# A change to a kernel

A Trainium2 kernel in raw Bass. Each change is traced through the code before it is run; then its result is given, and at the end why.

## The inputs

The reference program's inputs, by name, type and shape:

~~~text
x: float32 [256, 512]
src: int32 [8192]
dst: int32 [8192]
L0_gnn_W: float32 [512, 512]
L0_gnn_b: float32 [512]
L0_gnn_diffusion_weights: float32 [4]
L0_mix_w_qkv: float32 [1536, 512]
L0_mix_w_out: float32 [512, 512]
L0_mix_gamma: float32 [512]
L0_ffn_w_gating: float32 [512, 16]
L0_ffn_w1: float32 [16, 512, 64]
L0_ffn_w2: float32 [16, 64, 512]
L1_gnn_W1: float32 [512, 512]
L1_gnn_a_src1: float32 [8, 64]
L1_gnn_a_dst1: float32 [8, 64]
L1_gnn_b1: float32 [512]
L1_gnn_g1: float32 [512]
L1_gnn_beta1: float32 [512]
L1_gnn_W2: float32 [512, 512]
L1_gnn_a_src2: float32 [1, 512]
L1_gnn_a_dst2: float32 [1, 512]
L1_gnn_b2: float32 [512]
L1_gnn_g2: float32 [512]
L1_gnn_beta2: float32 [512]
L1_mix_W_qkv: float32 [512, 1536]
L1_mix_W_out: float32 [512, 512]
L1_mix_b_out: float32 [512]
L1_ffn_Wr: float32 [512, 8]
L1_ffn_br: float32 [8]
L1_ffn_W1: float32 [8, 512, 64]
L1_ffn_b1: float32 [8, 64]
L1_ffn_W2: float32 [8, 64, 512]
L1_ffn_b2: float32 [8, 512]
~~~

## The kernel

This version passes the check below. Parts that the changes do not touch are left out, as marked.

~~~python
import concourse.bass as bass
from concourse import mybir
from contextlib import ExitStack
def gps_two_layers(nc, A, out):
    f32, bf16, f32r = mybir.dt.float32, mybir.dt.bfloat16, mybir.dt.float32r
    i32, u32 = mybir.dt.int32, mybir.dt.uint32
    ALU, ACT, AX = mybir.AluOpType, mybir.ActivationFunctionType, mybir.AxisListType
    P = 128
    N, D = A["x"].shape
    T = N // P
    C = D // P
    EDGES = A["src"].shape[0]
    ET = EDGES // P
    H, HD = 8, 64
    STEPS = A["diffusion"].shape[0] - 1
    EXPERTS = (16, 8)
    FF = 64
    CAP0 = max(min(N, int(N * 2 * 2.0 / EXPERTS[0])), 4)
    CAP1 = max(1, -int(-1.25 * N * 2 // EXPERTS[1]))
# ... lines 20 to 26 left out
    with ctx:
        def sb(name, shape, dt=f32):
            return ctx.enter_context(nc.sbuf_tensor(name, shape, dt))
        def sem(name):
            return ctx.enter_context(nc.semaphore(name))
        UNIT, RAWS = 2 * D, 18
# ... lines 33 to 44 left out
        class Weight:
# ... lines 46 to 54 left out
            def low(self, c):
# ... lines 56 to 62 left out
        w_gate = sb("w_gate", [P, C, EXPERTS[0]])
        w_router = sb("w_router", [P, C, EXPERTS[1]])
        row_names = ["b_gnn0", "gamma0", "b1", "g1", "beta1", "b2", "g2", "beta2", "b_out1"]
        rows = sb("rows", [P, len(row_names), D])
        row = {n: rows[:, i, :] for i, n in enumerate(row_names)}
# ... lines 68 to 82 stand in the diff
        minus_half = sb("minus_half", [P, T])
        edges = sb("edges", [P, 2, ET])
        turn = sb("turn", [P, ET])
        radix = sb("radix", [P, ET])
        xa = sb("xa", [P, T, D])
        xb = sb("xb", [P, T, D])
        xn = sb("xn", [P, T, D])
        xT = sb("xT", [P, C, N])
        q = sb("q", [P, T, D])
        v = sb("v", [P, T, D])
        with nc.sbuf_tensor("xT_lo", [P, C, N], f32r) as xT_lo:
            pass
        ek = sb("ek", [P, T, D])
# ... lines 96 to 102 left out
        hr = sb("hr", [P, T, D])
# ... lines 104 to 106 left out
        both_hi = sb("both_hi", [P, 2, T * D], f32r)
        both_lo = sb("both_lo", [P, 2, T * D], f32r)
        high = [b[:, i, t * D:(t + 1) * D] for b in (both_hi, both_lo) for i in range(2) for t in range(T)]
# ... lines 110 to 114 left out
        x_rows = sb("x_rows", [P, T, D])
        b_down1 = x_rows[0:EXPERTS[1], 0, :]
# ... lines 117 to 124 left out
        hx = sb("hx", [P, T, H, HD + 1])
        h2 = ek
        g_a = hr
        g_b = x_rows
        x1g = xn
# ... lines 130 to 140 stand in the diff
        junk = [g[:, :, :].rearrange("p t (a n) -> p (t a) n", a=2) for g in (g_a, g_b)]
        attblk = sb("attblk", [P, C, 2 * H])
        stats = sb("stats", [P, T, 6])
        mv = sb("mv", [P, T, 2])
        veps = sb("veps", [P, T])
# ... lines 146 to 154 left out
        E0 = EXPERTS[0]
# ... lines 156 to 168 left out
        bank = [ctx.enter_context(nc.psum_tensor(f"bank{i}", [P, 512], f32)) for i in range(8)]
        x_in, edges_in, small_in, b_down_in = [sem("x_in0"), sem("x_in1")], sem("edges_in"), sem("small_in"), sem("b_down_in")
        raw_in = [sem(f"raw_in{i}") for i in range(RAWS)]
        b_down_ready = sem("b_down_ready")
        selectors_ready = sem("selectors_ready")
        consts, iota_ready, iota_bf_ready = sem("consts"), sem("iota_ready"), sem("iota_bf_ready")
        var_ready, rstd_ready, xn_ready = sem("var_ready"), sem("rstd_ready"), sem("xn_ready")
        xT_full, xT_ready = sem("xT_full"), [sem("xT_ready0"), sem("xT_ready1")]
        k_full, kmax_ready, ekT_ready, ek_full, ek_ready = (sem(n) for n in
            ["k_full", "kmax_ready", "ekT_ready", "ek_full", "ek_ready"])
        q_full, q_shifted, q_exp, q_ready, qT_full, qT_ready = (sem(n) for n in
            ["q_full", "q_shifted", "q_exp", "q_ready", "qT_full", "qT_ready"])
        v_full, v_ready, ctx_full, ctx_ready = (sem(n) for n in
            ["v_full", "v_ready", "ctx_full", "ctx_ready"])
        yT_full, yT_ready, o_full, mix_ready = (sem(n) for n in
            ["yT_full", "yT_ready", "o_full", "mix_ready"])
        onehot_used, turn_ready, steps_ready = sem("onehot_used"), sem("turn_ready"), sem("steps_ready")
        onehot_ready, sums_full, countT_ready, count_full, linked_ready, count_ready = (sem(n) for n in
            ["onehot_ready", "sums_full", "countT_ready", "count_full", "linked_ready", "count_ready"])
        h_full, hr_ready, walk_rounded, walk_ready, twice_full = (sem(n) for n in
            ["h_full", "hr_ready", "walk_rounded", "walk_ready", "twice_full"])
        inner_made, inner_rounded, inner_ready, inner_full, reach_ready = (sem(n) for n in
            ["inner_made", "inner_rounded", "inner_ready", "inner_full", "reach_ready"])
        reached_full, sum_made, centred_ready, mix_scaled, xb_scaled = (sem(n) for n in
            ["reached_full", "sum_made", "centred_ready", "mix_scaled", "xb_scaled"])
        logits_full, shift_ready, gexp_ready, masks_ready, pos_full = (sem(n) for n in
            ["logits_full", "shift_ready", "gexp_ready", "masks_ready", "pos_full"])
        gate_ready, gateT_full, gateT_rounded, gateT_ready, spread_full = (sem(n) for n in
            ["gate_ready", "gateT_full", "gateT_rounded", "gateT_ready", "spread_full"])
        up_full, up_ready, gated, down_full = (sem(n) for n in
            ["up_full", "up_ready", "gated", "down_full"])
        wa_full, wa_ready, al_full, al_ready, alT_full, alT_rounded, alT_ready = (sem(n) for n in
            ["wa_full", "wa_ready", "al_full", "al_ready", "alT_full", "alT_rounded", "alT_ready"])
        src_full, max_ready, mT_full, mT_rounded, mT_ready, hx_full, hx_ready = (sem(n) for n in
            ["src_full", "max_ready", "mT_full", "mT_rounded", "mT_ready", "hx_full", "hx_ready"])
        dst_full, z_ready, max_full, shifted, exp_ready, weight_ready = (sem(n) for n in
            ["dst_full", "z_ready", "max_full", "shifted", "exp_ready", "weight_ready"])
        agg_full, y_ready, elu_exp, out_ready, stored = (sem(n) for n in
            ["agg_full", "y_ready", "elu_exp", "out_ready", "stored"])
        degree_ready = sem("degree_ready")
# ... lines 209 to 214 stand in the diff
        dve_step, pool_step = sem("dve_step"), sem("pool_step")
        xT_read = {1: (h_full, 2), 2: (up_full, 4), 3: (v_full, 4), 4: (hx_full, 4)}
        last_read = {"k0": (k_full, 2), "q0": (q_full, 2), "v0": (v_full, 2), "gnn0": (h_full, 2),
                     "out0": (o_full, 2), "w1t": (waT_full, 1), "w2t": (wa_full, 3),
                     "up0": (up_full, 4), "down0": (down_full, 2), "gat1": (hx_full, 2),
# ... lines 220 to 224 left out
        def half(b, i, n=N):
            return bank[b][:, i * n:(i + 1) * n]
        @block.sync
        def _(sp):
# ... lines 229 to 236 left out
            sp.dma_start(b_down1, A["b_down1"]).then_inc(b_down_in, 16)
            sp.dma_start(w_gate[:, :, :], A["gate"]).then_inc(small_in, 16)
            sp.dma_start(diffusion[:, :], A["diffusion"].partition_broadcast(P)).then_inc(small_in, 16)
            for n in row_names:
                sp.dma_start(row[n], A[n].partition_broadcast(P)).then_inc(small_in, 16)
# ... lines 242 to 256 left out
        def _(pool):
            n = [0]
            def then(ins):
                n[0] += 1
                ins.then_inc(pool_step, 1)
                pool.wait_ge(pool_step, n[0])
            def fill(dst, base, pattern, cm):
                then(nc.gpsimd.affine_select(out=dst, in_=dst.bitcast(f32), compare_op=ALU.not_equal, fill=1.0,
                                             base=base, pattern=pattern, channel_multiplier=cm))
            nc.gpsimd.iota(iota_i[:, :], pattern=[[1, N]], base=0, channel_multiplier=0).then_inc(iota_ready, 1)
# ... lines 267 to 272 stand in the diff
                    pool.wait_ge(var_ready, T * i + t + 1)
                    nc.gpsimd.tensor_tensor(rstd[:, t:t + 1], veps[:, t:t + 1], minus_half[:, t:t + 1], ALU.pow)\
                        .then_inc(rstd_ready, 1)
            roots(0)
            then(nc.gpsimd.memset(headmask[:, :, :], 0.0))
            fill(headmask[0:64, :, :], 0, [[2, C], [-1, H]], 0)
            fill(headmask[64:128, :, :], 1, [[2, C], [-1, H]], 0)
            pool.wait_ge(small_in, SMALLS)
            then(nc.gpsimd.memset(ones[:, :], 1.0))
            then(nc.gpsimd.affine_select(out=before[:, :], in_=ones[:, :], compare_op=ALU.is_gt, fill=0.0,
                                         base=0, pattern=[[1, P]], channel_multiplier=-1))
            for a in range(2):
                then(nc.gpsimd.tensor_tensor(attblk[:, :, a * H:(a + 1) * H], headmask[:, :, :],
# ... lines 286 to 288 left out
                pool.wait_ge(var_ready, T + t + 1)
                nc.gpsimd.tensor_tensor(rstd[:, t:t + 1], veps[:, t:t + 1], minus_half[:, t:t + 1], ALU.pow)\
                    .then_inc(rstd_ready, 1)
                pool.wait_ge(mix_scaled, t + 1)
                nc.gpsimd.tensor_tensor(mixed[:, t, :], mixed[:, t, :], x_rows[:, t, :], ALU.add).then_inc(mix_ready, 1)
# ... lines 294 to 302 stand in the diff
            pool.wait_ge(xT_full, 6)
            nc.gpsimd.tensor_scalar(xn[:, :, :], xn[:, :, :], -1.0, None, ALU.add).then_inc(xn_less_one, 1)
            for t in range(T):
                pool.wait_ge(hx_ready, t + 1)
                nc.gpsimd.tensor_tensor(hx[:, t, :, 0:HD], hx[:, t, :, 0:HD],
                                        row["b1"].rearrange("p (h n) -> p h n", h=H), ALU.add).then_inc(hx_biased, 1)
            w = Weight("v1")
            for c in range(C):
                pool.wait_ge(w_high, 2 * C + c + 1)
                nc.gpsimd.tensor_tensor(w.low(c), w.at(c), high[c].bitcast(f32), ALU.subtract).then_inc(v_low, 1)
# ... lines 313 to 316 left out
        def _(act):
            def copy(dst, src):
                return nc.scalar.activation(dst, src, ACT.Copy)
            def xT_part(i, b):
# ... lines 321 to 323 left out
                copy(xT[:, :, 0:P], bank[b][:, :].rearrange("p (c n) -> p c n", c=C)).then_inc(xT_ready[0], 1)
            def mix_exps(L, parts=range(C)):
                for m in parts:
# ... lines 327 to 329 left out
                    nc.scalar.activation(ekT[:, m, :], half(4 + m // 2, m % 2), ACT.Exp,
# ... lines 331 to 335 left out
            def mix_v(L, banks, tiles=range(T)):
                for t in tiles:
# ... lines 338 to 340 left out
                    copy(v[:, t, :], bank[banks[t]][:, :]).then_inc(v_ready, 1)
            def yT_part(L, banks, parts=range(2)):
                for j in parts:
# ... lines 344 to 346 left out
                    copy(yT[:, 2 * j:2 * j + 2, :], bank[banks[j]][:, :].rearrange("p (c n) -> p c n", c=2))\
                        .then_inc(yT_ready, 1)
            def gate_exp(L):
                act.wait_ge(shift_ready, L + 1)
                nc.scalar.activation(prob[:, :, 0:EXPERTS[L]], lg[:, :, 0:EXPERTS[L]], ACT.Exp)\
# ... lines 352 to 361 left out
                                         scale=degree[:, t:t + 1]).then_inc(walk_rounded, 1)
            def inner_high():
                for t in range(T):
                    act.wait_ge(inner_made, t + 1)
# ... lines 366 to 372 stand in the diff
                        act.wait_ge(onehot_used, j - RING + 1)
                    nc.scalar.activation(onehot[:, j % RING, P:P + N], iota_bf[:, :], ACT.Sign,
                                         bias=turn[:, j:j + 1]).then_inc(steps_ready, 1)
            for a, n in enumerate(("src", "dst")):
# ... lines 377 to 387 left out
            for t in range(T):
                act.wait_ge(ek_full, t + 1)
                copy(ek[:, t, :], bank[4 + t][:, :]).then_inc(ek_ready, 1)
            for j in range(2):
                act.wait_ge(qT_full, j + 1)
                copy(qT[:, 2 * j:2 * j + 2, :], bank[4 + j][:, :].rearrange("p (c n) -> p c n", c=2))\
# ... lines 394 to 396 left out
            copy(count[:, :, :], bank[3][:, :].rearrange("p (c n) -> p c n", c=T)).then_inc(count_ready, 1)
# ... lines 398 to 404 left out
            copy(waT, bank[0][0:2 * H, :]).then_inc(waT_ready, 1)
            act.wait_ge(wa_full, 1)
            copy(wa[:, :, 0:2 * H], bank[6][:, 0:C * A2].rearrange("p (c n) -> p c n", c=C)[:, :, 0:2 * H])
            copy(wa[:, 0, 2 * H:A2], bank[6][:, 2 * H:A2]).then_inc(wa_ready, 1)
            def weight_high(w, c, slot):
                act.wait_ge(*arrived(w.unit(c)))
                copy(high[slot], w.at(c)).then_inc(w_high, 1)
            gate_exp(0)
            for m in range(8):
# ... lines 414 to 416 left out
                nc.scalar.activation(hid[:, m, :], half(m // 2, m % 2), ACT.Relu).then_inc(up_ready, 1)
            def hx_part(t):
                act.wait_ge(hx_full, t + 1)
                copy(hx[:, t, :, 0:HD], bank[2 + t][:, :].rearrange("p (h n) -> p h n", h=H)).then_inc(hx_ready, 1)
# ... lines 421 to 427 stand in the diff
                    nc.scalar.activation(logit[:, s, 2 * j:2 * j + 2, :], logit[:, s, 2 * j:2 * j + 2, :],
                                         ACT.Exp).then_inc(exp_ready, 1)
            def edge_logits(j):
                act.wait_ge(dst_full, j + 1)
                for s in range(T):
                    for h in range(2):
                        hh = 2 * j + h
                        nc.scalar.activation(logit[:, s, hh, :], half((0, 6)[j % 2], h), ACT.Identity,
# ... lines 436 to 442 left out
            def xT_high_part(t):
                act.wait_ge(xT_ready[t], 3)
                copy(xT_hi[:, :, t * P:(t + 1) * P], xT[:, :, t * P:(t + 1) * P]).then_inc(xT_high, 1)
# ... lines 446 to 449 left out
            copy(wa[:, 1:C:2, 2 * H:A2], bank[7][:, 0:C * A2].rearrange("p (c n) -> p c n", c=C)[:, 1:C:2, 2 * H:A2])\
                .then_inc(wa_ready, 1)
            alT_part(0, 6)
            act.wait_ge(al_full, 1)
# ... lines 454 to 460 stand in the diff
            act.wait_ge(down_full, 2)
            edge_logits(0)
            edge_logits(1)
            exp_weights(0)
# ... lines 465 to 475 left out
            for t in range(T):
                act.wait_ge(ek_full, 2 + t + 1)
                copy(ek[:, t, :], bank[2 + t][:, :]).then_inc(ek_ready, 1)
            elu(0, (1,))
            act.wait_ge(wa_full, 3)
            copy(wa[:, 2, 2 * H:A2], bank[7][:, 2 * A2 + 2 * H:3 * A2]).then_inc(wa_ready, 1)
            xT_part(3, 0)
            act.wait_ge(kinv_ready, 1)
            for m in range(C):
                act.wait_ge(qT_full, 2 + m // 2 + 1)
                nc.scalar.activation(qT[:, m, :], half(4 + m // 2, m % 2), ACT.Copy,
                                     scale=kinv[:, m:m + 1]).then_inc(qT_ready, 1)
            act.wait_ge(ctx_full, 2)
            for r in range(2):
                p0, p1 = r * HD, (r + 1) * HD
                copy(ctxbd[p0:p1, :, p0:p1], bank[3][p0:p1, :].rearrange("p (m n) -> p m n", m=C)[:, :, p0:p1])\
# ... lines 492 to 494 left out
            copy(al[:, :, 0:2], bank[7][:, N:N + T * 2].rearrange("p (t a) -> p t a", t=T))\
                .then_inc(al_ready, 1)
            act.wait_ge(al_ready, 2)
            act.wait_ge(src_full, 5)
            for s in range(T):
# ... lines 500 to 506 stand in the diff
            yT_part(1, (5, 4))
            elu(1)
            xT_part(4, 3)
            gate_exp(1)
            nc.scalar.activation(kmax[:, 0:1], b_up1[:, 0:1], ACT.Gelu)
            act.wait_ge(gexp_ready, 2)
            for m in range(C):
# ... lines 514 to 516 left out
                nc.scalar.activation(hid[:, m, :], half(m // 2, m % 2), ACT.Gelu, bias=b_up1[:, m:m + 1])\
                    .then_inc(up_ready, 1)
        @block.vector
        def _(dve):
            n = [0]
            V = nc.vector
            def go(ins):
                n[0] += 1
                ins.then_inc(dve_step, 1)
                return ins
            def settle(but=0):
                dve.wait_ge(dve_step, n[0] - but)
# ... lines 529 to 553 left out
            def norm_rows(i, dst, src, t):
                dve.wait_ge(rstd_ready, T * i + t + 1)
                V.tensor_scalar(dst, src, mv[:, t, 0:1], rstd[:, t:t + 1], ALU.subtract, ALU.mult)\
# ... lines 557 to 575 left out
            def q_less_max(t, b):
                V.tensor_tensor(q[:, t, :].rearrange("p (h n) -> p h n", h=H), heads_of(b),
                                bc(qmax[:, t, :], [P, H, HD]), ALU.subtract).then_inc(q_shifted, 1)
            def q_shift(L, banks):
                for t in range(T):
                    q_max(L, t, banks[t])
                for t in range(T):
                    settle(T - 1 - t)
                    q_less_max(t, banks[t])
# ... lines 585 to 608 left out
            def weight_low(w, c, slot, count):
                dve.wait_ge(w_high, count)
                V.tensor_tensor(w.low(c), w.at(c), high[slot].bitcast(f32), ALU.subtract).then_inc(w_low, 1)
            def gates(L, b, pb):
                E = EXPERTS[L]
                dve.wait_ge(logits_full, L + 1)
                x = bank[b][:, N:N + T * E].rearrange("p (t e) -> p t e", t=T)
                lgE, pE = lg[:, :, 0:E], prob[:, :, 0:E]
                def pairs(a):
                    return a[:, :, 0:2 * E].rearrange("p t (a e) -> p t a e", a=2)
                if L:
                    go(V.tensor_tensor(lgE, x, b_router[:, :].unsqueeze(1).broadcast_to([P, T, E]), ALU.add))
# ... lines 621 to 624 left out
                V.tensor_tensor(lgE, x, bc(peak[:, :], [P, T, E]), ALU.subtract).then_inc(shift_ready, 1)
# ... lines 626 to 630 left out
                go(V.tensor_tensor(pE, pE, bc(total[:, :], [P, T, E]), ALU.mult))
# ... lines 632 to 639 left out
                largest(0, lambda t: prob[:, t, 0:E])
                io = iota_f[:, 0:E].unsqueeze(1).broadcast_to([P, T, E])
                m1, m2 = mask[:, :, 0:E], mask[:, :, E:2 * E]
                if L == 0:
                    go(V.tensor_copy(top_f[:, :, 0], top_i[:, 0, :, 0]))
                    settle()
                    go(V.tensor_tensor(m1, io, bc(top_f[:, :, 0], [P, T, E]), ALU.is_equal))
# ... lines 647 to 651 left out
                    V.tensor_tensor(m2, io, bc(top_f[:, :, 1], [P, T, E]), ALU.is_equal).then_inc(masks_ready, 1)
                    value = top[:, :, :, 0].rearrange("p a t -> p t a")
                else:
                    go(V.tensor_copy(top_f[:, :, :], top_i[:, 0, :, 0:2]))
                    settle()
                    V.tensor_tensor(pairs(mask), iota_f[:, 0:E].unsqueeze(1).unsqueeze(1).broadcast_to([P, T, 2, E]),
                                    bc(top_f[:, :, :], [P, T, 2, E]), ALU.is_equal).then_inc(masks_ready, 1)
                    value = top[:, 0, :, 0:2]
                def normed(dst, src):
# ... lines 661 to 664 left out
                    go(V.tensor_tensor(dst, src, bc(total[:, :], [P, T, 2]), ALU.mult))
# ... lines 666 to 668 left out
                pos = bank[pb][:, 0:T * 2 * E].rearrange("p (t e) -> p t e", t=T)
                if L == 0:
                    go(V.tensor_scalar(poss[:, 0, 0:E], bank[pb][:, T * 2 * E:T * 2 * E + E], float(CAP0), None,
                                       ALU.min))
                    go(V.scalar_tensor_tensor(kept[:, :, 0:E], pos[:, :, 0:E], float(CAP0), m1, ALU.is_lt, ALU.mult))
                    settle(1)
                    go(V.tensor_tensor(poss[:, :, E:2 * E], pos[:, :, E:2 * E],
                                       poss[:, 0:1, 0:E].broadcast_to([P, T, E]), ALU.add))
                    settle()
                    go(V.scalar_tensor_tensor(kept[:, :, E:2 * E], poss[:, :, E:2 * E], float(CAP0), m2,
                                              ALU.is_lt, ALU.mult))
                else:
                    go(V.tensor_reduce(poss[:, :, 0:E], pos.rearrange("p t (a e) -> p t e a", a=2), AX.X, ALU.add))
                    settle()
                    for a, m in enumerate((m1, m2)):
                        go(V.scalar_tensor_tensor(kept[:, :, a * E:(a + 1) * E], poss[:, :, 0:E], float(CAP1), m,
# ... lines 685 to 690 left out
                    normed(weight[:, :, :], weight[:, :, :])
                settle()
                go(V.tensor_tensor(pairs(kept), pairs(kept), bc(weight[:, :, :], [P, T, 2, E]), ALU.mult))
                settle()
                V.tensor_tensor(gate[:, :, 0:E], kept[:, :, 0:E], kept[:, :, E:2 * E], ALU.add).then_inc(gate_ready, 1)
# ... lines 696 to 702 stand in the diff
                def scaled(j):
                    dve.wait_ge(up_ready, 8 * L + 2 * j + 2)
                    dve.wait_ge(spread_full, 4 * L + j + 1)
                    two = slice(2 * j, 2 * j + 2)
                    V.tensor_tensor(hid[:, two, :], hid[:, two, :],
                                    bank[banks[j]][:, :].rearrange("p (c n) -> p c n", c=2), ALU.mult)\
# ... lines 709 to 740 left out
                    ins.then_inc(onehot_ready, 1)
            onehots(0, 20)
            dve.wait_ge(sign_loaded, 1)
            k_max(0)
            onehots(20, 40)
# ... lines 746 to 754 stand in the diff
            def counts():
                dve.wait_ge(sums_full, 1)
                go(V.tensor_copy(sums[:, 0, :], bank[2][:, 0:N]))
                go(V.tensor_scalar(steps[:, 1:N + 1], bank[3][:, 0:N], 0.5, None, ALU.mult))
                settle()
                go(V.tensor_scalar(steps[:, 0:1], steps[:, N:N + 1], -1.0, None, ALU.mult))
                settle()
                go(V.tensor_tensor(sums[:, 1, :], steps[:, 1:N + 1], steps[:, 0:N], ALU.subtract))
# ... lines 763 to 776 left out
            def hidden_rows(t):
                dve.wait_ge(h_full, t + 1)
                V.tensor_tensor(hr[:, t, :], bank[t][:, :], row["b_gnn0"], ALU.add).then_inc(hr_ready, 1)
# ... lines 780 to 810 left out
                go(V.tensor_scalar(inner[:, t, :], linked[:, t, :].bitcast(f32), degree_w[:, 0, t:t + 1], None, ALU.mult))
            for t in range(T):
                sl = reach[:, t, t * P:(t + 1) * P]
                go(V.scalar_tensor_tensor(sl, ident[:, :], row_sum_w[:, t:t + 1], sl, ALU.mult, ALU.add))
            for t in range(T):
# ... lines 816 to 822 stand in the diff
            for t in range(T):
                dve.wait_ge(twice_full, T)
                V.scalar_tensor_tensor(inner[:, t, :], bank[2][:, t * N:(t + 1) * N], degree_w[:, 1, t:t + 1],
                                       inner[:, t, :], ALU.mult, ALU.add).then_inc(inner_made, 1)
            for t in range(T):
                dve.wait_ge(inner_rounded, t + 1)
                dve.wait_ge(inner_made, t + 1)
                V.tensor_tensor(inner_lo[:, t, :], inner[:, t, :], inner_hi[:, t, :].bitcast(f32), ALU.subtract)\
                    .then_inc(inner_ready, 1)
            def mixture(t):
                dve.wait_ge(o_full, t + 1)
                variance(1, t, bank[t][:, :], eps_degree[:, t:t + 1], degree_sq[:, t:t + 1])
                V.scalar_tensor_tensor(mixed[:, t, :], bank[t][:, :], mv[:, t, 0:1], row["gamma0"],
                                       ALU.subtract, ALU.mult).then_inc(centred_ready, 1)
# ... lines 837 to 873 left out
            def xT_low_part(t):
                cols = slice(t * P, (t + 1) * P)
                dve.wait_ge(xT_ready[t], 3)
                dve.wait_ge(xT_high, t + 1)
                V.tensor_tensor(xT_lo[:, :, cols], xT[:, :, cols], xT_hi[:, :, cols].bitcast(f32), ALU.subtract)\
# ... lines 879 to 886 left out
                if t == 0:
                    xT_low_part(0)
            xT_part(2, 1)
            xT_low_part(1)
# ... lines 891 to 897 stand in the diff
            for j in range(4):
                dve.wait_ge(src_full, j + 1)
                settle(3 if j else 0)
                if j > 1:
                    dve.wait_ge(max_ready, j - 1)
                for h in range(2):
                    for t in range(T):
                        if h or t:
                            go(ins)
                        ins = V.tensor_tensor_reduce(out=junk[j % 2][:, 2 * h + t, :], in0=half(PAIR[j], h),
# ... lines 908 to 916 left out
            go(V.tensor_tensor(less[:, :, 0:H], al[:, :, H:2 * H], mx[:, :, :], ALU.subtract))
            V.scalar_tensor_tensor(less[:, :, H:2 * H], al[:, :, H:2 * H], SLOPE, mx[:, :, :],
                                   ALU.mult, ALU.subtract).then_inc(max_ready, 1)
            go(V.tensor_scalar(al_slope[:, :, :], al[:, :, 0:H], SLOPE, None, ALU.mult))
            def less_max(j):
                dve.wait_ge(max_full, j + 1)
                for s in range(T):
                    for h in range(2):
# ... lines 925 to 927 left out
                        ins = V.scalar_tensor_tensor(z, half((1, 7)[j % 2], h), al_slope[:, s, hh:hh + 1], z,
                                                     ALU.add, ALU.max)
                    ins.then_inc(shifted, 1)
            def edge_weights(j):
                for s in range(T):
                    dve.wait_ge(exp_ready, 2 * j + s + 1)
                    z = logit[:, s, 2 * j:2 * j + 2, :]
                    V.scalar_tensor_tensor(z, z, BIG, countT[:, s:s + 1, :].broadcast_to([P, 2, N]), ALU.min, ALU.mult)\
# ... lines 936 to 942 stand in the diff
            less_max(0)
            less_max(1)
            k_max(1, (0,))
            less_max(2)
# ... lines 947 to 957 left out
            def centred(g, t):
                go(V.scalar_tensor_tensor(g_a[:, t, :], g_a[:, t, :], mv[:, t, 0:1], row[("g1", "g2")[g]],
                                          ALU.subtract, ALU.mult))
                settle()
            def normal(g, t):
                dve.wait_ge(rstd_ready, T * (4 + g) + t + 1)
                V.scalar_tensor_tensor(g_a[:, t, :], g_a[:, t, :], rstd[:, t:t + 1], row[("beta1", "beta2")[g]],
# ... lines 965 to 973 left out
            def divided(u, t):
                heads, cols = slice(4 * u, 4 * u + 4), slice(4 * u * HD, 4 * (u + 1) * HD)
# ... lines 976 to 979 left out
                go(V.tensor_tensor(g_a[:, t, cols].rearrange("p (h n) -> p h n", h=4), src[:, :, 0:HD],
# ... lines 981 to 1000 left out
            dve.wait_ge(src_full, 5)
            for t in range(T):
                go(V.tensor_tensor_reduce(out=junk[0][:, t, :], in0=half(2, 0), in1=far[:, t, :],
# ... lines 1004 to 1008 left out
            V.scalar_tensor_tensor(mz[:, :, 0:1], mx[:, :, 0:1], SLOPE, mx[:, :, 0:1], ALU.mult, ALU.max)\
                .then_inc(max_ready, 1)
            dve.wait_ge(z_ready, 18)
            z = logit[:, :, 0, :]
# ... lines 1013 to 1019 stand in the diff
                V.tensor_tensor(logit[:, s, 0, :], logit[:, s, 0, :], half(7, 0), ALU.subtract).then_inc(shifted, 1)
            for s in range(T):
                dve.wait_ge(exp_ready, 8 + s + 1)
                V.scalar_tensor_tensor(logit[:, s, 0, :], logit[:, s, 0, :], BIG, countT[:, s, :], ALU.min, ALU.mult)\
                    .then_inc(weight_ready, 1)
            def rows_ready(t):
                dve.wait_ge(hx_full, 2 + t + 1)
                V.tensor_tensor(h2[:, t, :], bank[5 - t][:, :], row["b2"], ALU.add).then_inc(hx_ready, 1)
# ... lines 1028 to 1031 left out
            go(V.tensor_tensor(mixed[:, :, :], mixed[:, :, :], row["b_out1"].unsqueeze(1).broadcast_to([P, T, D]),
# ... lines 1033 to 1039 left out
            def spread_of(t):
# ... lines 1041 to 1048 left out
                go(V.scalar_tensor_tensor(g_a[:, t, :], bank[(3, 7)[t]][:, :], mv[:, t, 0:1], row["g2"],
                                          ALU.subtract, ALU.mult))
            def scaled(t):
# ... lines 1052 to 1054 left out
                V.scalar_tensor_tensor(g_a[:, t, :], g_a[:, t, :], mx[:, t, 3:4], row["beta2"],
# ... lines 1056 to 1082 left out
        def _(pe):
            mm = nc.tensor.matmul
            def product(dst, lhs, rhs, k):
                for c in range(k):
                    ins = mm(dst, lhs(c), rhs(c), start=c == 0, stop=c == k - 1)
# ... lines 1088 to 1093 left out
            def xT_made(i, src, banks, tiles=range(T)):
                for t in tiles:
                    pe.wait_ge(xn_ready, T * i + t + 1)
                    for c in range(C):
                        ins = nc.tensor.transpose(bank[banks[t]][:, c * P:(c + 1) * P], src[:, t, c * P:(c + 1) * P],
                                                  ident[:, :])
                    ins.then_inc(xT_full, 1)
            def rows_of(name, banks, full, i, tiles=range(T)):
                w = Weight(name)
                for t in tiles:
                    pe.wait_ge(xT_ready[t], i + 1)
                    for c in range(C):
                        if t == 0:
                            pe.wait_ge(*arrived(w.unit(c)))
                        ins = mm(bank[banks[t]][:, :], xT_at(c, t), w.at(c), start=c == 0, stop=c == C - 1)
                    ins.then_inc(full, 1)
            def k_of(name, full, i, parts=range(C)):
# ... lines 1111 to 1113 left out
                for m in parts:
                    for c in range(C):
                        pe.wait_ge(*arrived(w.unit(c)))
                        ins = mm(half(4 + m // 2, m % 2), w.at(c, m * P, (m + 1) * P), xT_at(c),
                                 start=c == 0, stop=c == C - 1)
                    if m % 2:
                        ins.then_inc(full, 1)
            def ek_made(L, banks):
                for t in range(T):
                    for m in range(C):
                        ins = nc.tensor.transpose(bank[banks[t]][:, m * P:(m + 1) * P], ekT[:, m, t * P:(t + 1) * P],
                                                  ident[:, :])
                    ins.then_inc(ek_full, 1)
            def qT_made(banks):
                for j in range(2):
                    for m in (2 * j, 2 * j + 1):
                        for t in range(T):
                            o = (m % 2) * N + t * P
                            ins = nc.tensor.transpose(bank[banks[j]][:, o:o + P], q[:, t, m * P:(m + 1) * P],
                                                      ident[:, :])
                    ins.then_inc(qT_full, 1)
            def context(b):
                for m in range(C):
                    cols = slice(m * P, (m + 1) * P)
                    ins = product(bank[b][:, cols], lambda t: ek[:, t, cols], lambda t: v[:, t, cols], T)
                ins.then_inc(ctx_full, 1)
            def yT_made(L, banks):
                for m in range(C):
                    ins = mm(half(banks[m // 2], m % 2), ctxbd[:, m, :], qT[:, m, :], start=True, stop=True)
                    if m % 2:
                        ins.then_inc(yT_full, 1)
            def attn_out(name, t, part=range(C)):
                w = Weight(name)
                weights_in(w)
                for m in part:
# ... lines 1149 to 1157 stand in the diff
                pe.wait_ge(masks_ready, L + 1)
                mm(bank[b][:, 0:E2], before[:, :], mask[:, 0, 0:E2], start=True, stop=True)
                mm(bank[b][:, E2:2 * E2], ones[:, :], mask[:, 0, 0:E2], start=True, stop=False)
                mm(bank[b][:, E2:2 * E2], before[:, :], mask[:, 1, 0:E2], start=False, stop=True)
                mm(bank[b][:, 2 * E2:2 * E2 + E], ones[:, :], mask[:, 0, 0:E], start=True, stop=False)
                mm(bank[b][:, 2 * E2:2 * E2 + E], ones[:, :], mask[:, 1, 0:E], start=False, stop=True)\
                    .then_inc(pos_full, 1)
            def gate_rows(L, b):
                E = EXPERTS[L]
                pe.wait_ge(gate_ready, L + 1)
                for t in range(T):
                    ins = nc.tensor.transpose(bank[b][0:E, t * P:(t + 1) * P], gate[:, t, 0:E], ident[:, :])
                ins.then_inc(gateT_full, 1)
            def gate_spread(L, banks):
# ... lines 1172 to 1179 stand in the diff
                w = Weight(name)
                weights_in(w)
                for m in range(m0, m1):
                    for c in part:
                        ins = mm(half(m // 2, m % 2), w.at(c, m * P, (m + 1) * P), xT_at(c),
# ... lines 1185 to 1187 left out
            def down(name, t, dst, k, L, opened, part=None):
                w = Weight(name)
                cols = slice(t * P, (t + 1) * P)
                for m in part or range(k):
# ... lines 1192 to 1194 left out
                    ins = mm(dst, hid[:, m, cols], w.at(m), start=m == 0 and not opened, stop=m == k - 1)
# ... lines 1196 to 1198 left out
            def rows_split(name, dst, t, chunks=range(C)):
                w, (slot, low_ready, count) = Weight(name), SPLIT[name]
                cols = slice(t * P, (t + 1) * P)
                pe.wait_ge(xT_low, t + 1)
                for c in chunks:
                    pe.wait_ge(low_ready, count + c + 1)
                    mm(dst, xT_hi[:, c, cols], high[slot + c], start=c == 0, stop=False)
                    mm(dst, xT_hi[:, c, cols], w.low(c), start=False, stop=False)
                    ins = mm(dst, xT_lo[:, c, cols], high[slot + c], start=False, stop=c == C - 1)
                return ins
            def narrow_rows(dst, w, i):
                for t in range(T):
                    pe.wait_ge(xT_ready[t], i + 1)
                return product(dst, w, xT_at, C)
            def logits(b, L, i, tiles=range(T)):
                E = EXPERTS[L]
                for t in tiles:
                    pe.wait_ge(xT_ready[t], i + 1)
                    ins = product(bank[b][:, N + t * E:N + (t + 1) * E], lambda c: xT_at(c, t),
                                  lambda c: (w_router if L else w_gate)[:, c, 0:E], C)
# ... lines 1219 to 1225 left out
            def idle_turns(b, count):
                for _ in range(count):
                    mm(half(b, 0), iota_bf[:, 0:P], iota_bf[:, :], start=True, stop=True)
# ... lines 1229 to 1235 left out
            def counts(j0, j1):
                for j in range(j0, j1):
# ... lines 1238 to 1240 left out
                    ins = mm(half(2 + j % 2, 0), onehot[:, j % RING, 0:P], onehot[:, j % RING, P:P + N],
# ... lines 1242 to 1272 left out
            def linked_times(b, rhs_hi, rhs_lo, full):
                for t in range(T):
                    for s in range(T):
                        adj = linked[:, s, t * P:(t + 1) * P]
                        mm(bank[b][:, t * N:(t + 1) * N], adj, rhs_hi[:, s, :], start=s == 0, stop=False)
                        ins = mm(bank[b][:, t * N:(t + 1) * N], adj, rhs_lo[:, s, :], start=False, stop=s == T - 1)
                    ins.then_inc(full, 1)
# ... lines 1280 to 1299 left out
            for m in range(C):
                ins = mm(bank[0][0:2 * H, :], attblk[:, m, :], w1t.at(m), start=m == 0, stop=m == C - 1)
# ... lines 1302 to 1324 left out
            def node_rows(g, b, i):
                k, o = ((2 * H, 0), (2, 2 * H))[g]
                narrow_rows(bank[b][0:k, 0:N], lambda c: wa[:, c, o:o + k], i).then_inc(alT_full, 1)
            def node_terms(g, b):
# ... lines 1329 to 1336 stand in the diff
            attention_weights(7, 1)
            attention_weights(7, 3).then_inc(wa_full, 1)
# ... lines 1339 to 1356 stand in the diff
            pe.wait_ge(al_ready, 1)
            pe.wait_ge(max_ready, 5)
            pe.wait_ge(hx_ready, 1)
            for t in range(T):
                ins = nc.tensor.transpose(bank[2][0:2 * H, t * P:(t + 1) * P], less[:, t, :], ident[:, :])
            ins.then_inc(mT_full, 1)
            k_of("k1", k_full, 2, (0,))
# ... lines 1364 to 1371 stand in the diff
            k_of("k1", k_full, 2, (1,))
            target_rows(2)
            pe.wait_ge(q_shifted, 3)
            k_of("k1", k_full, 2, (2,))
# ... lines 1376 to 1408 left out
            gat2 = Weight("gat2")
            weights_in(gat2)
            pe.wait_ge(qT_ready, 2 + C)
            pe.wait_ge(ctx_ready, 4)
# ... lines 1413 to 1419 stand in the diff
            pe.wait_ge(max_ready, 6)
            for t in range(T):
                ins = nc.tensor.transpose(bank[6][0:1, t * P:(t + 1) * P], mz[:, t, 0:1], ident[:, :])
            ins.then_inc(mT_full, 1)
            for c in (2, 3):
# ... lines 1425 to 1431 stand in the diff
                ins = product(bank[(2, 6)[t]][:, 0:1], lambda s: logit[:, s, 0, t * P:(t + 1) * P],
                              lambda s: ones[:, 0:1], T)
            ins.then_inc(sum_full, 1)
            pe.wait_ge(hx_ready, 4)
# ... lines 1436 to 1456 left out
            up("up1", 2, 3, (3,))
            up("up1", 3, C, (0, 1))
            gate_spread(1, (2, 5))
            up("up1", 3, C, (2, 3))
# ... lines 1461 to 1474 stand in the diff
    c = a.shape[0] // 128
    return a.reshape(c, 128, -1).transpose(1, 0, 2)
def kernel(**inputs):
    import numpy as np
# ... lines 1479 to 1491 left out
    arrays = {
        "x": a["x"], "src": a["src"], "dst": a["dst"],
# ... lines 1494 to 1508 left out
        "down1": experts_out(a["L1_ffn_W2"]), "b_down1": a["L1_ffn_b2"],
# ... lines 1510 to 1518 left out
~~~

## The check

Each version is built for the chip and then run in the instruction-level simulator with its race detector on. The run must end, and the outputs must be finite and agree with the reference within bounds. A version can fail by a data race, a semaphore race, a deadlock, NaN or inf, wrong values, a read of memory that it has not written, or a refusal by the build. The simulator fills memory that was never written with NaN and refuses most reads of bytes that still belong to an earlier tile.

## Change 1, to the kernel above

~~~diff
--- before.py
+++ after.py
@@ -68,15 +68,15 @@
         diffusion = sb("diffusion", [P, STEPS + 1])
         b_router = sb("b_router", [P, EXPERTS[1]])
         b_up1 = sb("b_up1", [P, C])
-        b_down_hi = sb("b_down_hi", [EXPERTS[1], D], f32r)
-        b_down_lo = sb("b_down_lo", [EXPERTS[1], D], f32r)
+        LOW = 32
+        b_down = sb("b_down", [2 * LOW + EXPERTS[1], D], f32r)
         att1 = sb("att1", [P, 2, C])
         att2 = sb("att2", [P, 2, C])
         ident = sb("ident", [P, P])
         ones = sb("ones", [P, P])
         before = sb("before", [P, P])
-        pick = sb("pick", [2 * H, 2 * H, P], f32r)
-        spread = sb("spread", [EXPERTS[0], 8, 2, FF], f32r)
+        pick = sb("pick", [LOW + 2 * H, 2 * H, P], f32r)
+        spread = sb("spread", [LOW + EXPERTS[0], 8, 2, FF], f32r)
         headmask = sb("headmask", [P, C, H])
         iota_bf = sb("iota_bf", [P, N], bf16)
         iota_f = sb("iota_f", [P, EXPERTS[0]])
@@ -130,11 +130,8 @@
         A2 = 2 * H + 2
         wa = sb("wa", [P, C, A2])
         al = sb("al", [P, T, 2 * H])
-        rows_hi = sb("rows_hi", [EXPERTS[0], 2, N], f32r)
-        rows_lo = sb("rows_lo", [EXPERTS[0], 2, N], f32r)
-        alT_hi, alT_lo = rows_hi[:, 1, :], rows_lo[:, 1, :]
-        mT_hi, mT_lo = rows_hi[:, 0, :], rows_lo[:, 0, :]
-        gateT_hi, gateT_lo = rows_hi[:, 1, :], rows_lo[:, 1, :]
+        stacked = sb("stacked", [2 * LOW + EXPERTS[1], 2, N], f32r)
+        alT, mT, gateT = stacked[:, 1, :], stacked[:, 0, :], stacked[:, 1, :]
         mx = sb("mx", [P, T, H])
         less = sb("less", [P, T, 2 * H])
         mz = less[:, :, 0:H]
@@ -209,6 +206,7 @@
         kinv_ready, sign_loaded = sem("kinv_ready"), sem("sign_loaded")
         xn_less_one, sum_full = sem("xn_less_one"), sem("sum_full")
         waT_full, waT_ready = sem("waT_full"), sem("waT_ready")
+        gate_copied = sem("gate_copied")
         w_high, w_low, v_low = sem("w_high"), sem("w_low"), sem("v_low")
         hx_biased = sem("hx_biased")
         xT_high, xT_low = sem("xT_high"), sem("xT_low")
@@ -267,6 +265,8 @@
             then(nc.gpsimd.memset(minus_half[:, :], -0.5))
             then(nc.gpsimd.memset(ident[:, :], 0.0))
             fill(ident[:, :], 0, [[-1, P]], 1)
+            then(nc.gpsimd.memset(stacked[:, :, :].bitcast(f32), 0.0))
+            then(nc.gpsimd.memset(b_down[:, :].bitcast(f32), 0.0))
             nc.gpsimd.memset(ctxbd[:, :, :], 0.0).then_inc(consts, 1)
             def roots(i):
                 for t in range(T):
@@ -294,9 +294,12 @@
             roots(2)
             pool.wait_ge(masks_ready, 1)
             then(nc.gpsimd.memset(spread[:, :, :, :].bitcast(f32), 0.0))
-            fill(spread[:, :, :, :], 0, [[-2, 8], [-1, 2], [0, FF]], 1)
+            for p in (0, LOW):
+                fill(spread[p:p + EXPERTS[0], :, :, :], 0, [[-2, 8], [-1, 2], [0, FF]], 1)
             then(nc.gpsimd.memset(pick[:, :, :].bitcast(f32), 0.0))
-            nc.gpsimd.affine_select(out=pick[:, :, :], in_=pick[:, :, :].bitcast(f32), compare_op=ALU.not_equal,
+            fill(pick[0:2 * H, :, :], 0, [[-1, 2 * H], [0, P]], 1)
+            low = pick[LOW:LOW + 2 * H, :, :]
+            nc.gpsimd.affine_select(out=low, in_=low.bitcast(f32), compare_op=ALU.not_equal,
                                     fill=1.0, base=0, pattern=[[-1, 2 * H], [0, P]], channel_multiplier=1)\
                 .then_inc(selectors_ready, 1)
             roots(3)
@@ -366,7 +369,9 @@
                     copy(inner_hi[:, t, :], inner[:, t, :]).then_inc(inner_rounded, 1)
             def gateT_part(L, b):
                 act.wait_ge(gateT_full, L + 1)
-                copy(gateT_hi[0:EXPERTS[L], :], bank[b][0:EXPERTS[L], 0:N]).then_inc(gateT_rounded, 1)
+                copy(gateT[0:EXPERTS[L], :], bank[b][0:EXPERTS[L], 0:N]).then_inc(gateT_rounded, 1)
+                if L:
+                    copy(gateT[2 * LOW:2 * LOW + EXPERTS[1], :], bank[b][0:EXPERTS[1], 0:N]).then_inc(gate_copied, 1)
             def steps_part(j0, j1):
                 for j in range(j0 + 1, j1, 2):
                     if j >= RING:
@@ -421,7 +426,7 @@
             def alT_part(g, b):
                 k = (2 * H, 2)[g]
                 act.wait_ge(alT_full, g + 1)
-                copy(alT_hi[0:k, :], bank[b][0:k, 0:N]).then_inc(alT_rounded, 1)
+                copy(alT[0:k, :], bank[b][0:k, 0:N]).then_inc(alT_rounded, 1)
             def exp_weights(j):
                 for s in range(T):
                     act.wait_ge(shifted, 2 * j + s + 1)
@@ -454,7 +459,7 @@
             copy(al[:, :, :], bank[4][:, N:N + T * 2 * H].rearrange("p (t n) -> p t n", t=T)).then_inc(al_ready, 1)
             hx_part(1)
             act.wait_ge(mT_full, 1)
-            copy(mT_hi[:, :], bank[2][0:2 * H, 0:N]).then_inc(mT_rounded, 1)
+            copy(mT[0:2 * H, :], bank[2][0:2 * H, 0:N]).then_inc(mT_rounded, 1)
             for c in range(C):
                 weight_high(Weight("v1"), c, c)
             act.wait_ge(al_ready, 1)
@@ -500,7 +505,7 @@
                 nc.scalar.activation(logit[:, s, 0, :], half(3, 0), ACT.Identity,
                                      bias=al[:, s, 0:1]).then_inc(z_ready, 1)
             act.wait_ge(mT_full, 2)
-            copy(mT_hi[0:1, :], bank[6][0:1, 0:N]).then_inc(mT_rounded, 1)
+            copy(mT[0:1, :], bank[6][0:1, 0:N]).then_inc(mT_rounded, 1)
             for s in range(T):
                 act.wait_ge(shifted, 8 + s + 1)
                 nc.scalar.activation(logit[:, s, 0, :], logit[:, s, 0, :], ACT.Exp).then_inc(exp_ready, 1)
@@ -696,7 +701,7 @@
             def gateT_part(L, b):
                 E = EXPERTS[L]
                 dve.wait_ge(gateT_rounded, L + 1)
-                V.tensor_tensor(gateT_lo[0:E, :], bank[b][0:E, 0:N], gateT_hi[0:E, :].bitcast(f32), ALU.subtract)\
+                V.tensor_tensor(gateT[LOW:LOW + E, :], bank[b][0:E, 0:N], gateT[0:E, :].bitcast(f32), ALU.subtract)\
                     .then_inc(gateT_ready, 1)
             def gate_hidden(L, banks):
                 pairs = 4 if L == 0 else 2
@@ -746,9 +751,11 @@
             q_shift(0, (0, 1))
             onehots(40, 60)
             dve.wait_ge(b_down_in, 16)
-            go(V.tensor_copy(b_down_hi[:, :], b_down1))
-            settle()
-            V.tensor_tensor(b_down_lo[:, :], b_down1, b_down_hi[:, :].bitcast(f32), ALU.subtract)\
+            EL = EXPERTS[1]
+            go(V.tensor_copy(b_down[0:EL, :], b_down1))
+            V.tensor_copy(b_down[LOW:LOW + EL, :], b_down1).then_inc(b_down_ready, 1)
+            settle()
+            V.tensor_tensor(b_down[2 * LOW:2 * LOW + EL, :], b_down1, b_down[0:EL, :].bitcast(f32), ALU.subtract)\
                 .then_inc(b_down_ready, 1)
             onehots(60, 64)
             q_norm(0)
@@ -816,7 +823,7 @@
                 dve.wait_ge(walk_rounded, t + 1)
                 V.scalar_tensor_tensor(walk_lo[:, t, :], linked[:, t, :].bitcast(f32), degree[:, t:t + 1],
                                        walk_hi[:, t, :].bitcast(f32), ALU.mult, ALU.subtract).then_inc(walk_ready, 1)
-            dve.wait_ge(b_down_ready, 1)
+            dve.wait_ge(b_down_ready, 2)
             for t in range(T):
                 go(V.tensor_scalar(x_rows[:, t, :], xa[:, t, :], row_sum[:, t:t + 1], None, ALU.mult))
             settle()
@@ -891,7 +898,7 @@
             def alT_part(g, b):
                 k = (2 * H, 2)[g]
                 dve.wait_ge(alT_rounded, g + 1)
-                V.tensor_tensor(alT_lo[0:k, :], bank[b][0:k, 0:N], alT_hi[0:k, :].bitcast(f32), ALU.subtract)\
+                V.tensor_tensor(alT[LOW:LOW + k, :], bank[b][0:k, 0:N], alT[0:k, :].bitcast(f32), ALU.subtract)\
                     .then_inc(alT_ready, 1)
             alT_part(0, 6)
             PAIR = (0, 1, 6, 7)
@@ -936,7 +943,7 @@
                         .then_inc(weight_ready, 1)
             q_max(1, 0, 5)
             dve.wait_ge(mT_rounded, 1)
-            V.tensor_tensor(mT_lo[:, :], bank[2][0:2 * H, 0:N], mT_hi[:, :].bitcast(f32), ALU.subtract)\
+            V.tensor_tensor(mT[LOW:LOW + 2 * H, :], bank[2][0:2 * H, 0:N], mT[0:2 * H, :].bitcast(f32), ALU.subtract)\
                 .then_inc(mT_ready, 1)
             settle()
             q_less_max(0, 5)
@@ -1013,7 +1020,7 @@
             go(V.scalar_tensor_tensor(z, z, SLOPE, z, ALU.mult, ALU.max))
             settle()
             dve.wait_ge(mT_rounded, 2)
-            V.tensor_tensor(mT_lo[0:1, :], bank[6][0:1, 0:N], mT_hi[0:1, :].bitcast(f32), ALU.subtract)\
+            V.tensor_tensor(mT[LOW:LOW + 1, :], bank[6][0:1, 0:N], mT[0:1, :].bitcast(f32), ALU.subtract)\
                 .then_inc(mT_ready, 1)
             dve.wait_ge(max_full, 5)
             for s in range(T):
@@ -1149,9 +1156,8 @@
                     ins = mm(bank[t][:, :], yT[:, m, t * P:(t + 1) * P], w.at(m), start=m == 0,
                              stop=m == C - 1)
                 return ins
-            def selected(dst, selector, rows_hi, rows_lo):
-                mm(dst, selector, rows_hi, start=True, stop=False)
-                return mm(dst, selector, rows_lo, start=False, stop=True)
+            def selected(dst, selector, rows):
+                return mm(dst, selector, rows, start=True, stop=True)
             def positions(L, b):
                 E2 = 2 * EXPERTS[L]
                 E = EXPERTS[L]
@@ -1172,8 +1178,8 @@
                 E = EXPERTS[L]
                 pe.wait_ge(gateT_ready, L + 1)
                 for m in range(len(banks) * 2):
-                    ins = selected(half(banks[m // 2], m % 2), spread[0:E, m, :, :].rearrange("p a f -> p (a f)"),
-                                   gateT_hi[0:E, :], gateT_lo[0:E, :])
+                    ins = selected(half(banks[m // 2], m % 2),
+                                   spread[0:LOW + E, m, :, :].rearrange("p a f -> p (a f)"), gateT[0:LOW + E, :])
                     if m % 2:
                         ins.then_inc(spread_full, 1)
             def up(name, m0, m1, part=range(C)):
@@ -1329,8 +1335,7 @@
                 k = (2 * H, 2)[g]
                 for t in range(T):
                     dst, cols = bank[b][:, N + t * k:N + (t + 1) * k], slice(t * P, (t + 1) * P)
-                    mm(dst, alT_hi[0:k, cols], pick[0:k, 0:k, 0], start=True, stop=False)
-                    ins = mm(dst, alT_lo[0:k, cols], pick[0:k, 0:k, 0], start=False, stop=True)
+                    ins = mm(dst, alT[0:LOW + k, cols], pick[0:LOW + k, 0:k, 0], start=True, stop=True)
                 ins.then_inc(al_full, 1)
             rows_split("gat1", bank[2][:, :], 0).then_inc(hx_full, 1)
             xT_made(2, xn, (4, 1), (1,))
@@ -1339,18 +1344,18 @@
             node_rows(0, 6, 2)
             rows_split("q1", bank[5][:, :], 0, (0, 1))
             PAIR = (0, 1, 6, 7)
-            def broadcast(b, row, rows_hi, rows_lo, full):
+            def broadcast(b, row, rows, full):
                 for h in range(2):
-                    ins = selected(half(b, h), pick[:, row + h, :], rows_hi, rows_lo)
+                    ins = selected(half(b, h), pick[:, row + h, :], rows[0:LOW + 2 * H, :])
                 ins.then_inc(full, 1)
             pe.wait_ge(alT_ready, 1)
             pe.wait_ge(wa_ready, 2)
             for j in range(2):
-                broadcast(PAIR[j], 2 * j, alT_hi, alT_lo, src_full)
+                broadcast(PAIR[j], 2 * j, alT, src_full)
             rows_split("q1", bank[5][:, :], 0, (2, 3)).then_inc(q_full, 1)
-            broadcast(PAIR[2], 4, alT_hi, alT_lo, src_full)
+            broadcast(PAIR[2], 4, alT, src_full)
             rows_split("gat1", bank[3][:, :], 1, (0,))
-            broadcast(PAIR[3], 6, alT_hi, alT_lo, src_full)
+            broadcast(PAIR[3], 6, alT, src_full)
             rows_split("gat1", bank[3][:, :], 1, (1,))
             node_terms(0, 4)
             rows_split("gat1", bank[3][:, :], 1, (2, 3)).then_inc(hx_full, 1)
@@ -1364,8 +1369,8 @@
             def target_rows(j):
                 if j >= 2:
                     pe.wait_ge(shifted, 2 * (j - 2) + 2)
-                broadcast((0, 6)[j % 2], 2 * j, mT_hi, mT_lo, dst_full)
-                broadcast((1, 7)[j % 2], H + 2 * j, mT_hi, mT_lo, max_full)
+                broadcast((0, 6)[j % 2], 2 * j, mT, dst_full)
+                broadcast((1, 7)[j % 2], H + 2 * j, mT, max_full)
             pe.wait_ge(mT_ready, 1)
             target_rows(0)
             target_rows(1)
@@ -1413,7 +1418,7 @@
             mm(bank[5][:, :], xT_at(0, 0), gat2.at(0), start=True, stop=False)
             pe.wait_ge(alT_ready, 2)
             for a in range(2):
-                ins = selected(half((2, 3)[a], 0), pick[0:2, a, :], alT_hi[0:2, :], alT_lo[0:2, :])
+                ins = selected(half((2, 3)[a], 0), pick[0:LOW + 2, a, :], alT[0:LOW + 2, :])
             ins.then_inc(src_full, 1)
             node_terms(1, 7)
             mm(bank[5][:, :], xT_at(1, 0), gat2.at(1), start=False, stop=False)
@@ -1425,7 +1430,7 @@
                 ins = mm(bank[5][:, :], xT_at(c, 0), gat2.at(c), start=False, stop=c == 3)
             ins.then_inc(hx_full, 1)
             pe.wait_ge(mT_ready, 2)
-            selected(half(7, 0), pick[0:1, 0, :], mT_hi[0:1, :], mT_lo[0:1, :]).then_inc(max_full, 1)
+            selected(half(7, 0), pick[0:LOW + 1, 0, :], mT[0:LOW + 1, :]).then_inc(max_full, 1)
             rows_of("gat2", (5, 4), hx_full, 3, (1,))
             pe.wait_ge(weight_ready, 10)
             for t in range(T):
@@ -1461,14 +1466,12 @@
             idle_turns(7, 3)
             for t in range(T):
                 down("down1", t, bank[3 + t][:, :], C, 1, False, range(0, 2))
-            pe.wait_ge(b_down_ready, 1)
+            pe.wait_ge(b_down_ready, 2)
+            pe.wait_ge(gate_copied, 1)
             for t in range(T):
                 dst = bank[3 + t][:, :]
                 cols = slice(t * P, (t + 1) * P)
-                g_hi, g_lo = gateT_hi[0:EXPERTS[1], cols], gateT_lo[0:EXPERTS[1], cols]
-                mm(dst, g_hi, b_down_hi[:, :], start=False, stop=False)
-                mm(dst, g_hi, b_down_lo[:, :], start=False, stop=False)
-                mm(dst, g_lo, b_down_hi[:, :], start=False, stop=False)
+                mm(dst, gateT[:, cols], b_down[:, :], start=False, stop=False)
             for t in range(T):
                 down("down1", t, bank[3 + t][:, :], C, 1, False, range(2, C))
 def _chunks(a):
~~~

### Trace

1. The diff, in order.
- `b_down_hi`/`b_down_lo` become `b_down` [72, D]. `pick` grows to 48 partitions, `spread` to 48.
- `rows_hi`/`rows_lo` become `stacked` [72, 2, N]. `alT` and `gateT` are slot 1, `mT` is slot 0.
- New semaphore `gate_copied`.
- Pool: memsets of `stacked` and `b_down` before `consts`; second identity blocks at partition 32 of `spread` and `pick`.
- ACT: high parts go to partitions 0.., plus for L=1 a second gate copy to 64:72.
- DVE: low parts go to 32..; `b_down` is written three times; `b_down_ready` reaches 2.
- PE: `selected`, `node_terms`, `broadcast` and the bias product become one matmul each, with K up to 48 or 72.

2. Sizes. `half` puts two N-wide pieces in a 512-word bank, so N=256, T=2; the layouts give D=512, C=4. A tensor's bytes are reserved on all partitions. `b_down` takes 2 KiB where two tensors took 4 KiB; `stacked` takes 2 KiB where two took 4 KiB. `pick` and `spread` keep their row bytes. Space shrinks by 4 KiB.

3. Is the memset of `stacked` and `b_down` ordered before the first writers? Each goes through `then`, which increments `pool_step` and waits for it, so both have completed before `roots(0)` issues. `norm_rows(0, ..)` on DVE waits `rstd_ready`, and `xT_made` waits `xn_ready`. DVE reaches the `b_down` copies only after `k_max(0)` and `q_shift(0, (0, 1))`, whose data come through that chain. The writes of `alT`, `mT` and `gateT` wait on PE results that lie later still. Ordered.

4. `b_down` on DVE. First `go(copy -> 0:8)`, then copy -> 32:40 with `b_down_ready` 1, then `settle()`, which covers the copy to 0:8. The subtract reads `b_down1` and `b_down[0:8]`, both SBUF starting in quadrant 0, and writes 64:72 with `b_down_ready` 2. The Trainium skill's hang rule, in the VectorE perf modes page, concerns two SBUF inputs in different quadrants; these share one. The number of `go` calls is the same as before. The reuse of `x_rows`, which holds `b_down1`, waits for 2, and so does PE. Both increments come from DVE, and each wait asks for their total.

5. Other low parts: inputs are `bank[b][0:k]` and an SBUF slice at 0, output at partition 32. Only one SBUF tensor is read and only one PSUM tensor. Starts are 0, 32 and 64, with lengths at most 16. Nothing is illegal there.

6. Selector contents. `spread` is zeroed over 48 partitions, then 0:16 and 32:48 get a one where p = 2m + a. `pick` gets 0:16 through `fill` with its wait, then the block 32:48, which increments `selectors_ready`. Is the channel index counted from the slice's first partition? The Trainium skill does not say. The block at 32 with base 0 is right if it is relative, and an absolute index would leave the low block zero. The printed lines do not settle it; the affine pattern is normally applied to the operand's own channels.

7. Products at L=0: K=48. Rows 0:16 high, 16:32 zero from the memset, 32:48 low; the selector has ones at q and 32+q. The sum is high + low for m=0, 3 and 7.

8. Stale rows at L=1. `gate_spread(1, (2, 5))` has m=0..3 and K=40. `gateT` rows 8..15 hold older values. `spread` at m=3 has ones at 6 and 7, so rows 8..15 are zero. Rows 32:40 are fresh low parts. For `alT` g=1, K=34: columns a=0,1 of `pick` have ones at rows a and 32+a, and rows 2..15 multiply by zero. For `mT` the second time, K=33: column 0 has ones at rows 0 and 32. In `node_terms(1, 7)`, `pick[0:34, 0:2, 0]` is the identity on both blocks. Every stale row was written with finite numbers or zeroed, so no NaN enters.

9. Bias product, K=72. Rows 0:8 give g_hi·b_hi, rows 32:40 g_lo·b_hi, rows 64:72 g_hi·b_lo. `b_down` rows 8:32 and 40:64 are zero from the memset, and the stale `gateT` rows there are finite. These are the three former products. `start=False` follows `down1` parts 0 and 1, which opened the group. g_lo is covered by `gateT_ready` 2 in `gate_spread`, the rows at 64 by `gate_copied` 1.

10. Write-after-read on `stacked`. Writers of slot 1 wait `alT_full` or `gateT_full`, incremented by later PE instructions; the PSUM page of the Trainium skill states that matmuls complete in program order. The extra gate copy touches 64:72, read only by the last product. `mT` writes wait `mT_full` in the same manner. DVE's 32:40 and ACT's 64:72 are disjoint.

11. PSUM reads of the gate bank. ACT's first copy increments `gateT_rounded`; for L=1 the second then reads `bank[b][0:8, 0:N]` with no wait, while DVE, released by `gateT_rounded` 2, reads the same range. Two readers can overlap in one bank and quadrant. The Trainium skill's PSUM page says reads against reads also collide on the chip. No bytes are changed by either, so as a memory race there is no conflict; only a detector that counts paired reads as a bank conflict would report it. This stays open as the main risk.

12. Can PE overwrite that bank before the second ACT copy? `gateT_ready` no longer covers it. Before the `gate_copied` wait PE writes banks 0/1 (`up1`), 2/5 (spread), 7 (`idle_turns(7, 3)`) and 3/4 (`down1`). The call naming b is left out. Bank 6 would be untouched by these; a bank in that list would need an ordering the printed lines do not show. No printed line shows a clash.

13. Deadlock: `gate_copied` is incremented unconditionally at L=1 by ACT right after `gateT_rounded`, and ACT waits on nothing new. Pool's additions wait only on their own steps.

14. Weighing. Values, initialisation, stale rows and semaphore counts close. The riskiest new access is ACT's second read of the gate bank, beside DVE's; the final use of its result is closed by `pe.wait_ge(gate_copied, 1)`, and paired reads alter no data. The forecast is a pass, with a bank conflict or race around that read as the likeliest failure.

Verdict before the run: it passes the check (chance of passing: 66 in 100).

### Result

The version failed with a data race.

~~~text
PsumBankConflict: PSUM bank conflict (core 0): DVE READ(bank7) and the earlier Activation READ(bank7) both use PSUM bank 7, partitions 0-31, and nothing orders them: the earlier instruction is Activation instruction #154 and engine DVE is only synchronized with Activation instructions through #153.
Prior Instruction I-538 : ACT Activation out=[dt.float32r@stacked_set+33024:[[512, 8], [1, 256]]] in=[dt.float32@bank7_set:[[512, 8], [1, 256]], 0, 1, 0] func=ActivationFunctionType.Copy  update:S[gate_copied]++1
Current Instruction I-1306 : DVE TensorTensor wait:S[gateT_rounded]>=2 out=[dt.float32r@stacked_set+16640:[[512, 8], [1, 256]]] in=[dt.float32@bank7_set:[[512, 8], [1, 256]], dt.float32@stacked_set+256:[[512, 8], [1, 256]]] op=AluOpType.subtract  update:S[gateT_ready]++1
~~~

## Trying a fix

Step 11 found this pair: Activation #154 (I-538), the second gate copy with `gate_copied`, reads bank7, partitions 0-31, while I-1306 waits only for `gateT_rounded` 2, raised by #153. DVE must also wait for `gate_copied`; no other printed split gained a second ACT read.

~~~diff
--- before.py
+++ after.py
@@ -702,4 +702,6 @@
                 E = EXPERTS[L]
                 dve.wait_ge(gateT_rounded, L + 1)
+                if L:
+                    dve.wait_ge(gate_copied, 1)
                 V.tensor_tensor(gateT[LOW:LOW + E, :], bank[b][0:E, 0:N], gateT[0:E, :].bitcast(f32), ALU.subtract)\
                     .then_inc(gateT_ready, 1)
~~~

At L=1 the subtract now starts after both ACT reads of bank 7, so the reported pair is ordered. `gateT_ready` 2 then also covers the second copy for later PE writes. ACT issues both copies without waiting on the DVE subtract or anything after it, so no cycle arises, and `gate_copied` still totals 1. Space is unchanged. A further fault hidden behind this one, perhaps in left-out lines or in the values of the stacked products, remains the main risk. Chance of passing: 88 in 100.

The patched version passed the check.

The run confirms that waiting for `gate_copied` before the subtract closes the reported pair, and no second fault showed; the patched version was not run on a chip. It cures the fault and keeps the whole change. At L=1 it gives up only the overlap of the second copy with the DVE subtract, which the bank rule forbids. Raising `gateT_rounded` from the second copy at L=1 would be another place to mend.

## Why change 1 failed

The deciding rule is in the Trainium skill's PSUM page: two different engines may not use one bank and quadrant at once, two reads included. In the earlier kernel ACT read the gate bank once, and that read's own increment released DVE.

A chip could be harmed where the two reads overlap in time: that page measured overlapping ScalarE and VectorE reads raising the collision error in 20 of 20 executes, with mostly wrong data.

The trace in hindsight. Step 11 cited the rule and then set it aside: "No bytes are changed by either, so as a memory race there is no conflict". The page it cites says that colliding reads return wrong data, so unchanged bytes are no defence. The printed waits already showed the gap, and the check does report paired reads. Step 14 repeated "paired reads alter no data" and leaned to a pass.

Step 12 is too easy as well. It lists `idle_turns(7, 3)` before `pe.wait_ge(gate_copied, 1)` and says that no printed line shows a clash. The run put the gate in bank 7, and no printed line of change 1 orders those PE writes after the second ACT read. Left-out lines might order them; that pair was not reported, and no run shows it. In the patched version the second read comes before the subtract that raises `gateT_ready` to 2, and `gate_spread(1, (2, 5))` waits for that count before those turns.

Step 6 left the channel index open; Pool counts from the operand's start partition, so the low block is right.

To carry over. When a second read of a PSUM bank is added after the instruction whose increment releases another engine, check that the other engine's accesses to the same bank and quadrant are ordered with it, reads included.
